# A change to a kernel

A Trainium2 kernel in raw Bass. Each change is traced through the code before it is run; then its result is given, and at the end why.

## The inputs

The reference program's inputs, by name, type and shape:

~~~text
x: float32 [16, 256, 256]
cond_256: float32 [16, 64]
cond_64: float32 [16, 64]
mask_SxS_bk1: bool [256, 256]
L0_cond_input_basis: float32 [64, 256]
L0_cond_mode_to_rank: float32 [64, 64]
L0_cond_output_basis: float32 [64, 256]
L1_cond_Wq: float32 [256, 256]
L1_cond_Wk: float32 [256, 256]
L1_cond_Wv: float32 [256, 256]
L1_cond_Wo: float32 [256, 256]
L1_cond_g1w: float32 [256, 64]
L1_cond_g1b: float32 [256]
L1_cond_b1w: float32 [256, 64]
L1_cond_b1b: float32 [256]
L1_cond_g2w: float32 [256, 64]
L1_cond_g2b: float32 [256]
L1_cond_b2w: float32 [256, 64]
L1_cond_b2b: float32 [256]
L1_cond_gate_w: float32 [1024, 256]
L1_cond_hid_w: float32 [1024, 256]
L1_cond_out_w: float32 [256, 1024]
L2_cond_Wqkv: float32 [768, 256]
L2_cond_bqkv: float32 [768]
L2_cond_Wout: float32 [256, 256]
L2_cond_bout: float32 [256]
L2_cond_Wc1: float32 [256, 320]
L2_cond_bc1: float32 [256]
L2_cond_Wc2: float32 [16, 256]
L2_cond_bc2: float32 [16]
L2_cond_We1: float32 [256, 64]
L2_cond_be1: float32 [256]
L2_cond_We2: float32 [256, 256]
L2_cond_be2: float32 [256]
L2_cond_ln_g: float32 [256]
L2_cond_ln_b: float32 [256]
L3_cond_Wq: float32 [256, 256]
L3_cond_Wk: float32 [256, 256]
L3_cond_Wv: float32 [256, 256]
L3_cond_Wo: float32 [256, 256]
L3_cond_rms_scale: float32 [256]
L3_cond_Wc: float32 [512, 64]
L3_cond_bc: float32 [512]
~~~

## The kernel

This version passes the check below. Parts that the changes do not touch are left out, as marked.

~~~python
from contextlib import ExitStack
import numpy as np
import concourse.bass as bass
from concourse import mybir
F32 = mybir.dt.float32
F32R = mybir.dt.float32r
BF16 = mybir.dt.bfloat16
ALU = mybir.AluOpType
ACT = mybir.ActivationFunctionType
AX = mybir.AxisListType.X
P = 128
NBATCH, S, D = 16, 256, 256
H, HD = 16, 16
TC, DC = S // P, D // P
C = 64
CA = C + 1
FF = 1024
FC = FF // P
HG = 4
NG = H // HG
HW = 32
PBUF = 8
LAYERS = (1, 2, 3)
FI = 0.3 * 0.7
BIG = -1e30
SHIFT = 96
SCORE_ROWS, SHIFTED_ROWS = SHIFT, SHIFT + 2
G1, B1, G2, B2, C1, SPEC, RANK, FIELD, SILU = 0, 2, 4, 6, 8, 10, 11, 12, 14
NV = 15
class Event:
    def __init__(self, sem, per):
        self.sem, self.per = sem, per
    def at(self, b, k):
        return b * self.per + k
class Ring:
    def __init__(self, sem, banks, readers):
        self.banks, self.readers, self.uses = banks, readers, list(readers)
        self.full = Event(sem, len(readers))
    def bank(self, use):
        return self.banks[self.uses.index(use) % 3]
    def wait_filled(self, eng, b, use):
        eng.wait_ge(self.full.sem, self.full.at(b, self.uses.index(use) + 1))
        return self.bank(use)
    def wait_free(self, pe, b, use):
        u = self.uses.index(use)
        if u >= 3:
            event, k = self.readers[self.uses[u - 3]]
            pe.wait_ge(event.sem, event.at(b, k))
        else:
            event, _ = self.readers[self.uses[u::3][-1]]
            pe.wait_ge(event.sem, event.at(b, 0))
        return self.bank(use)
def order_of(layer):
    F, B = "front", "back"
    p = lambda a, b: [(B, "probs", h) for h in range(a, b)]
    out = [(F, "load", 0), (B, "vectors", 0)]
    if layer == 1:
        out += [(F, "spec", 0)] + p(0, 2) + [(F, "rank", 0)] + p(2, 4) + [(F, "cond", 0)] + p(4, 8)
    else:
        out += p(0, 4) + [(F, "stage", 0)] + p(4, 8)
    out += [(B, "pv", 0), (F, "xT", 0)] + p(8, 12) + [(F, "qk", 0), (B, "pv", 1), (F, "v", 0)]
    if layer == 2:
        out += [(F, "coh1", 0)]
    out += p(12, 16) + [(B, "pv", 2), (B, "pv", 3)]
    if layer == 2:
        out += [(F, "coh2", 0), (B, "sumv", 0)]
    out += [(B, "tok", 0), (F, "smax", 0), (F, "smax", 1), (B, "oT", 0), (F, "smax", 2), (F, "smax", 3), (B, "wo", 0)]
    if layer == 1:
        out += [(F, "smax", 4), (F, "smax", 5), (F, "smax", 6), (B, "yT", 0), (F, "smax", 7)]
        for f in range(FC):
            out += [(B, "ffn", f), (F, "smax", 8 + f)]
        out += [(F, "max", 0), (B, "down", 0)]
    elif layer == 2:
        out += [(F, "smax", h) for h in range(4, H)] + [(F, "max", 0)]
    else:
        out += [(F, "smax", h) for h in range(4, H)] + [(B, "mod", 0), (F, "max", 0)]
    return out
def cond_resid_kernel(nc, ins, out):
    with ExitStack() as ctx:
        def sb(name, shape, dt=F32):
            return ctx.enter_context(nc.sbuf_tensor(name, shape, dt))
        def sem(name):
            return ctx.enter_context(nc.semaphore(name))
        banks = [ctx.enter_context(nc.psum_tensor(f"bank{i}", [P, 512], F32)) for i in range(8)]
        o_bank = banks[6:8]
        probs = sb("probs", [P, PBUF, TC, S])
        probs_flat = probs[:, :, :, :].rearrange("p h t s -> p (h t s)")
        class Carver:
            def __init__(self, flat):
                self.flat, self.at = flat, 0
            def __call__(self, shape):
                size = int(np.prod(shape[1:]))
                piece = self.flat[0:shape[0], self.at:self.at + size]
                self.at += size
                if len(shape) == 2:
                    return piece
                names = [f"d{i}" for i in range(len(shape) - 1)]
                return piece.rearrange(f"p ({' '.join(names)}) -> p {' '.join(names)}", **dict(zip(names, shape[1:])))
        setup, ffn = Carver(probs_flat), Carver(probs_flat)
        ot_raw = sb("ot_raw", [P, NG, S])
        setup_more = Carver(ot_raw[:, :, :].rearrange("p g s -> p (g s)"))
        ident = sb("ident", [P, P])
        ident_bf = sb("ident_bf", [P, P], BF16)
        below = setup([C, C])
        ones = sb("ones", [P, P])
# ... lines 106 to 113 left out
        w_basis = sb("w_basis", [P, DC, C])
        w_outb = sb("w_outb", [C, D])
# ... lines 116 to 120 left out
        w_c1 = sb("w_c1", [P, DC, D])
        w_c2 = sb("w_c2", [P, DC, H])
# ... lines 123 to 135 left out
        vp = [sb(f"vp{i}", [P, TC, H, HW]) for i in range(2)]
        coh = [sb(f"coh{i}", [P, TC, H]) for i in range(2)]
        cur_f, cur_b = sb("cur_f", [P, NV]), sb("cur_b", [P, NV])
        x_in, xt_in = sb("x_in", [P, TC, D]), sb("xt_in", [P, DC, S])
        h_spec, h_rank = sb("h_spec", [C, S]), sb("h_rank", [C, S])
        xn = sb("xn", [P, TC, D])
        xt = sb("xt", [P, DC, S])
        qk = sb("qk", [P, 4, S])
        qk_hi, qk_lo = sb("qk_hi", [P, 4, S], F32R), sb("qk_lo", [P, 4, S], F32R)
        rowmax = sb("rowmax", [P, TC, H])
        nm_hi, nm_lo = sb("nm_hi", [H, S], F32R), sb("nm_lo", [H, S], F32R)
        rz = sb("rz", [P, TC, H])
        on = sb("on", [P, TC, D])
# ... lines 149 to 156 left out
        c1t = xt_in
# ... lines 158 to 163 left out
        mtr = sb("mtr", [C, P])
# ... lines 165 to 175 left out
        def ev(name, per):
            return Event(sem(name), per)
        x_loaded, h_spec_ok, h_rank_ok, x1_ok = ev("x_loaded", 32), ev("h_spec_ok", 1), ev("h_rank_ok", 1), ev("x1_ok", 1)
# ... lines 179 to 182 left out
        c1_ok, zz_ok, ez_ok, coh_ok = ev("c1_ok", DC), ev("zz_ok", 1), ev("ez_ok", 1), ev("coh_ok", 3)
        rz_coh, on_field, attn2_ok = ev("rz_coh", TC), ev("on_field", TC), ev("attn2_ok", 1)
        rz_some, attn3_ok, sq3, ms3, inv3 = ev("rz_some", TC), ev("attn3_ok", 1), ev("sq3", TC), ev("ms3", 1), ev("inv3", 1)
        mod_l_ok, mod_ok, mod_sum, stored = ev("mod_l_ok", 1), ev("mod_ok", 2), ev("mod_sum", 4), ev("stored", 16)
        class Layer:
            def __init__(self, n):
# ... lines 189 to 196 left out
                front = {"spec": (h_spec_ok, 1), "rank": (h_rank_ok, 1), "cond": (x1_ok, 1)} if n == 1 else {}
                front |= {"xT": (self.xt, DC), "q": (self.q, 1), "k": (self.k, 1), "v": (self.vp, 1)}
                if n == 2:
                    front |= {"coh1": (c1_ok, DC), "coh2": (zz_ok, 1)}
                front |= {f"s{h}": (self.rowmax, h + 1) for h in range(H)} | {"max": (self.nm, 2)}
                self.front = Ring(sem(f"front_full{n}"), banks[0:3], front)
                back = {f"p{h}": (self.probs, h + 1) for h in range(H)}
                if n == 2:
                    back |= {"sumv": (on_field, TC)}
# ... lines 206 to 211 left out
                self.back = Ring(sem(f"back_full{n}"), banks[3:6], back)
        lay = {n: Layer(n) for n in LAYERS}
        L3 = lay[3]
        def run_layer(eng, L, step):
            order = order_of(L.n)
            def half_step(b, par, front, back):
                for side, what, n in order:
                    if side == "front" and front:
                        step(what, n, b + 1, 1 - par)
                    if side == "back" and back:
                        step(what, n, b, par)
            half_step(-1, 1, True, False)
            half_step(0, 0, True, True)
            half_step(1, 1, True, True)
            with eng.Fori(1, NBATCH // 2 - 1) as j:
                half_step(2 * j, 0, True, True)
                half_step(2 * j + 1, 1, True, True)
            half_step(NBATCH - 2, 0, True, True)
            half_step(NBATCH - 1, 1, False, True)
        def layer_gate(eng, n):
            if n == 1:
                eng.wait_ge(s_setup, 1)
            else:
                eng.wait_ge(lay[n - 1].x_new.sem, NBATCH)
            eng.wait_ge(s_ld[n], 16 * len(loads[n]))
        def rows(name, n):
            return ins[name].rearrange("(a d) -> a d", a=1).to_broadcast([n, ins[name].shape[0]])
# ... lines 239 to 250 left out
        def _(dve):
            count = [0]
            def link(a):
                count[0] += 1
                a.then_inc(s_vch, 1)
                dve.wait_ge(s_vch, count[0])
# ... lines 257 to 332 left out
            for n in LAYERS:
                L = lay[n]
                fr, bk = L.front, L.back
                def step(what, k, b, par):
                    if what == "load":
                        dve.wait_ge(L.xt.sem, L.xt.at(b, 0))
                        if n == 2:
                            dve.wait_ge(c1_ok.sem, c1_ok.at(b, 0))
                        dve.tensor_scalar(cur_f[:], cvec[:, :, b], 1.0, None, ALU.mult).then_inc(L.cur_f.sem, 1)
                    if what == "vectors":
                        if n == 1:
                            dve.wait_ge(yt_ok.sem, yt_ok.at(b, 0))
                        dve.tensor_scalar(cur_b[:], cvec[:, :, b], 1.0, None, ALU.mult).then_inc(L.cur_b.sem, 1)
                    if what == "cond":
                        bank = fr.wait_filled(dve, b, "cond")
                        dve.wait_ge(x_loaded.sem, x_loaded.at(b, 32))
                        dve.tensor_tensor(xres[:, b, :, :], bank[:, :].rearrange("p (t d) -> p t d", t=TC), x_in[:], ALU.add)\
                            .then_inc(x1_ok.sem, 1)
                        mean_square(b, stat, sq1, ms1)
                    if what == "xT" and n == 1:
# ... lines 353 to 355 left out
                    if what == "stage":
                        dve.wait_ge(L.xt.sem, L.xt.at(b, 0))
                        dve.tensor_scalar(xn[:], xres[:, b, :, :], 1.0, None, ALU.mult).then_inc(L.staged.sem, 1)
                    if what == "qk":
                        dve.wait_ge(L.qk_lo.sem, L.qk_lo.at(b, 0))
                        bank = fr.wait_filled(dve, b, "k")
# ... lines 362 to 367 left out
                        dve.wait_ge(L.q.sem, L.q.at(b, 1))
                        dve.wait_ge(L.k.sem, L.k.at(b, 1))
                        if not (isinstance(b, int) and b < 2):
                            dve.wait_ge(L.pv.sem, L.pv.at(b - 1, 0))
                        dve.wait_ge(L.stacked.sem, L.stacked.at(b, 0))
                        dve.tensor_copy(qk_hi[:], qk[:]).then_inc(L.qk_hi.sem, 1)
                    if what == "v" and n == 2:
                        if not (isinstance(b, int) and b < 2):
                            dve.wait_ge(L.pv.sem, L.pv.at(b - 1, 0))
                        bank = fr.wait_filled(dve, b, "v")
                        for t in range(TC):
                            a = dve.tensor_tensor(vp[par][:, t, :, 0:HD], bank[:, t * D:(t + 1) * D].rearrange("p (h d) -> p h d", h=H),
                                                  bv_rows[:, :].rearrange("p (h d) -> p h d", h=H), ALU.add)
                        a.then_inc(L.vp.sem, 1)
                    if what == "coh2":
                        bank = fr.wait_filled(dve, b, "coh2")
                        for t in range(TC):
                            a = dve.tensor_tensor(zz[:, t, :], bank[:, t * H:(t + 1) * H], bc2_rows[:], ALU.add)
                        a.then_inc(zz_ok.sem, 1)
                        dve.wait_ge(ez_ok.sem, ez_ok.at(b, 1))
                        dve.tensor_scalar(coh[par][:], ez[:], 1e-8, 1.0 + 1e-8, ALU.mult, ALU.add).then_inc(coh_ok.sem, 1)
                        dve.wait_ge(coh_ok.sem, coh_ok.at(b, 1))
                        dve.reciprocal(coh[par][:], coh[par][:]).then_inc(coh_ok.sem, 1)
                        dve.wait_ge(coh_ok.sem, coh_ok.at(b, 2))
                        dve.tensor_scalar(coh[par][:], coh[par][:], 1.0 - FI, None, ALU.mult).then_inc(coh_ok.sem, 1)
                    if what == "smax":
                        bank = fr.wait_filled(dve, b, f"s{k}")
                        dve.tensor_reduce(rowmax[:, :, k:k + 1], bank[:, :].rearrange("p (t s) -> p t s", t=TC), AX, ALU.max)\
                            .then_inc(L.rowmax.sem, 1)
                    if what == "max":
                        bank = fr.wait_filled(dve, b, "max")
                        dve.wait_ge(L.shifted.sem, L.shifted.at(b, 0))
                        dve.tensor_scalar(nm_hi[:], bank[0:H, 0:S], -1.0, None, ALU.mult).then_inc(L.nm.sem, 1)
                        dve.wait_ge(L.nm.sem, L.nm.at(b, 1))
                        dve.scalar_tensor_tensor(nm_lo[:], bank[0:H, 0:S], -1.0, nm_hi[:], ALU.mult, ALU.subtract).then_inc(L.nm.sem, 1)
                    if what == "pv" and k % 2 == 1:
                        dve.wait_ge(L.pv.sem, L.pv.at(b, k + 1))
                        dve.tensor_copy(ot_raw[:, k - 1:k + 1, :], o_bank[k // 2][:, :].rearrange("p (g s) -> p g s", g=2)).then_inc(L.o_raw.sem, 1)
                    if what == "tok":
                        for t in range(TC):
# ... lines 408 to 417 left out
                            dve.tensor_tensor(on[:, t, :].rearrange("p (h d) -> p h d", h=H), grid[:, :, 0:HD],
                                              rz[:, t, :].rearrange("p (h a) -> p h a", a=1).to_broadcast([P, H, HD]), ALU.mult)\
                                .then_inc(L.on.sem, 1)
                            if n == 2:
                                dve.wait_ge(L.on.sem, L.on.at(b, t + 1))
                                svb = bk.wait_filled(dve, b, "sumv")
                                dve.scalar_tensor_tensor(on[:, t, :], svb[:, 0:D], cur_b[:, FIELD + t:FIELD + t + 1], on[:, t, :],
                                                         ALU.mult, ALU.add).then_inc(on_field.sem, 1)
                    if what == "wo" and n == 1:
                        bank = bk.wait_filled(dve, b, "wo")
# ... lines 428 to 467 left out
                def mean_square(b, st, sq, ms):
                    dve.wait_ge(sq.sem, sq.at(b, TC))
                    dve.tensor_scalar(st[:, 1, :], st[:, 0, :], 1.0 / D, 1e-6, ALU.mult, ALU.add).then_inc(ms.sem, 1)
# ... lines 471 to 473 left out
        def _(sp):
# ... lines 475 to 479 left out
            def load_layer(n):
                for tile, name in loads[n]:
                    src = ins[name]
                    if len(src.shape) == 1:
                        src = rows(name, P)
                    sp.dma_start(tile[:], src).then_inc(s_ld[n], 16)
            load_layer(1)
            for n in LAYERS:
                L = lay[n]
# ... lines 489 to 492 left out
                def step(what, k, b, par):
                    if what == "load" and n == 1:
                        sp.wait_ge(x1_ok.sem, x1_ok.at(b, 0))
                        sp.wait_ge(s_setup, 1)
                        sp.dma_start(x_in[:], ins["x"][b].rearrange("(t p) d -> p t d", p=P)).then_inc(x_loaded.sem, 16)
                        sp.dma_start(xt_in[:], ins["x_t"][b]).then_inc(x_loaded.sem, 16)
                    if what == "qk":
                        sp.wait_ge(L.qk_hi.sem, L.qk_hi.at(b, 1))
                        for r, (q_part, k_part) in enumerate(((qk_hi, qk_hi), (qk_lo, qk_hi), (qk_hi, qk_lo))):
                            if r == 1:
                                sp.wait_ge(L.qk_lo.sem, L.qk_lo.at(b, 1))
                            for dst, src, c0 in ((qs[par], q_part, 0), (ks[par], k_part, DC)):
                                for c in range(DC):
                                    sp.dma_start(dst[HD * r:HD * (r + 1), 8 * c:8 * c + 8, :].bitcast(F32),
                                                 src[:, c0 + c, :].bitcast(F32)).then_inc(L.stacked.sem, 16)
                    if what == "max":
                        sp.wait_ge(L.nm.sem, L.nm.at(b, 2))
                        for r, part in enumerate((nm_hi, nm_lo)):
                            sp.dma_start(qs[par][SHIFT + r:SHIFT + r + 1, :, :].bitcast(F32),
                                         part[:, :].bitcast(F32)).then_inc(L.shifted.sem, 16)
                    if what == "mod":
                        sp.wait_ge(L3.x_new.sem, L3.x_new.at(b, 1))
                        sp.wait_ge(s_setup, 1)
                        sp.dma_start(out[b].rearrange("(t p) d -> p t d", p=P), xres[:, b, :, :]).then_inc(stored.sem, 16)
# ... lines 517 to 520 left out
        def _(pool):
# ... lines 522 to 536 left out
            for n in LAYERS:
                L = lay[n]
                def step(what, k, b, par):
                    if what == "cond":
                        rsqrt(b, stat, ms1, inv1)
                    if what == "qk":
                        pool.wait_ge(L.qk_hi.sem, L.qk_hi.at(b, 1))
                        pool.wait_ge(L.stacked.sem, L.stacked.at(b, 0))
                        pool.tensor_tensor(qk_lo[:], qk[:], qk_hi[:], ALU.subtract).then_inc(L.qk_lo.sem, 1)
                    if what == "yT":
                        rsqrt(b, statb, ms2, inv2)
                        pool.tensor_tensor(xres[:, b, :, :], xres[:, b, :, :], y[:], ALU.add).then_inc(xy_ok.sem, 1)
                    if what == "wo" and n == 3:
                        pool.wait_ge(mod_ok.sem, mod_ok.at(b, 0))
                        pool.wait_ge(L.cur_b.sem, L.cur_b.at(b, 1))
                        pool.tensor_tensor(mod_l[:], ones[0:CA, :], cur_b[0:CA, SILU:SILU + 1].to_broadcast([CA, P]), ALU.mult).then_inc(mod_l_ok.sem, 1)
                        rsqrt(b, statb, ms3, inv3)
                def rsqrt(b, st, ms, inv):
                    pool.wait_ge(ms.sem, ms.at(b, 1))
                    pool.tensor_tensor(st[:, 2, :], st[:, 1, :], half[:], ALU.pow).then_inc(inv.sem, 1)
# ... lines 557 to 559 left out
        def _(act):
# ... lines 561 to 565 left out
            for n in LAYERS:
                L = lay[n]
                fr, bk = L.front, L.back
                def step(what, k, b, par):
                    if what == "spec":
                        t = fr.wait_filled(act, b, "spec")
                        act.wait_ge(L.cur_f.sem, L.cur_f.at(b, 1))
                        act.activation(h_spec[:], t[0:C, 0:S], ACT.Identity, scale=cur_f[0:C, SPEC:SPEC + 1]).then_inc(h_spec_ok.sem, 1)
                    if what == "rank":
                        t = fr.wait_filled(act, b, "rank")
                        act.activation(h_rank[:], t[0:C, 0:S], ACT.Identity, scale=cur_f[0:C, RANK:RANK + 1]).then_inc(h_rank_ok.sem, 1)
                    if what == "cond":
                        act.wait_ge(x1_ok.sem, x1_ok.at(b, 1))
                        for t in range(TC):
                            act.activation(xn[:, t, :], xres[:, b, t, :], ACT.Square, accum_out=stat[:, 0, t:t + 1]).then_inc(sq1.sem, 1)
                    if what == "xT":
                        bank = fr.wait_filled(act, b, "xT")
# ... lines 583 to 590 left out
                    if what == "qk":
                        act.wait_ge(L.qk_lo.sem, L.qk_lo.at(b, 0))
                        bank = fr.wait_filled(act, b, "q")
# ... lines 594 to 600 left out
                    if what == "v" and n != 2:
                        if not (isinstance(b, int) and b < 2):
                            act.wait_ge(L.pv.sem, L.pv.at(b - 1, 0))
                        bank = fr.wait_filled(act, b, "v")
                        act.copy(vp[par][:, :, :, 0:HD], bank[:, :].rearrange("p (t h d) -> p t h d", t=TC, h=H)).then_inc(L.vp.sem, 1)
                    if what == "coh1":
                        bank = fr.wait_filled(act, b, "coh1")
# ... lines 608 to 645 left out
        def _(pe):
# ... lines 647 to 679 left out
            for n in LAYERS:
                L = lay[n]
                fr, bk = L.front, L.back
                w = wqkvo[n]
                def outputs_first(bank, weights, acts):
                    for c in range(DC):
                        for i in range(DC):
                            m = pe.matmul(bank[:, c * S:(c + 1) * S], weights[:, i, c * P:(c + 1) * P], acts[:, i, :],
                                          start=(i == 0), stop=(i == DC - 1))
                    return m
                def tokens_first(bank, acts, weights, n_in=DC, width=D):
                    for t in range(TC):
                        for i in range(n_in):
                            m = pe.matmul(bank[:, t * width:(t + 1) * width], acts[:, i, t * P:(t + 1) * P], weights[:, i, :],
                                          start=(i == 0), stop=(i == n_in - 1))
                    return m
                def transposes(bank, src):
                    for c in range(DC):
                        for t in range(TC):
                            m = pe.transpose(bank[:, c * S + t * P:c * S + (t + 1) * P], src[:, t, c * P:(c + 1) * P], ident[:])
                    return m
                def step(what, k, b, par):
                    if what == "spec":
                        pe.wait_ge(x_loaded.sem, x_loaded.at(b, 32))
                        fr.wait_free(pe, b, "spec")
                        for c in range(DC):
                            m = pe.matmul(fr.bank("spec")[0:C, 0:S], w_basis[:, c, :], xt_in[:, c, :], start=(c == 0), stop=(c == DC - 1))
                        m.then_inc(fr.full.sem, 1)
                    if what == "rank":
                        pe.wait_ge(h_spec_ok.sem, h_spec_ok.at(b, 1))
                        fr.wait_free(pe, b, "rank")
                        pe.matmul(fr.bank("rank")[:, 0:S], mtr[:], h_spec[:], start=True, stop=True).then_inc(fr.full.sem, 1)
                    if what == "cond":
                        pe.wait_ge(h_rank_ok.sem, h_rank_ok.at(b, 1))
                        fr.wait_free(pe, b, "cond")
                        for t in range(TC):
                            m = pe.matmul(fr.bank("cond")[:, t * D:(t + 1) * D], h_rank[:, t * P:(t + 1) * P], w_outb[:], start=True, stop=True)
                        m.then_inc(fr.full.sem, 1)
                    if what == "xT":
# ... lines 719 to 722 left out
                        fr.wait_free(pe, b, "xT")
                        transposes(fr.bank("xT"), xn).then_inc(fr.full.sem, 1)
                    if what == "qk":
                        pe.wait_ge(L.xt.sem, L.xt.at(b, 2))
                        for i, use in enumerate("qk"):
                            fr.wait_free(pe, b, use)
                            outputs_first(fr.bank(use), w[:, i], xt).then_inc(fr.full.sem, 1)
                    if what == "v":
                        fr.wait_free(pe, b, "v")
                        tokens_first(fr.bank("v"), xt, w[:, 2]).then_inc(fr.full.sem, 1)
                    if what == "coh1":
                        fr.wait_free(pe, b, "coh1")
                        outputs_first(fr.bank("coh1"), w_c1, xt).then_inc(fr.full.sem, 1)
                    if what == "coh2":
                        pe.wait_ge(c1_ok.sem, c1_ok.at(b, 2))
                        fr.wait_free(pe, b, "coh2")
                        tokens_first(fr.bank("coh2"), c1t, w_c2, width=H).then_inc(fr.full.sem, 1)
                    if what == "smax":
                        if k == 0:
                            pe.wait_ge(L.stacked.sem, L.stacked.at(b, 16 * 12))
                        fr.wait_free(pe, b, f"s{k}")
                        bank = fr.bank(f"s{k}")
# ... lines 745 to 749 left out
                        m.then_inc(fr.full.sem, 1)
                    if what == "max":
                        pe.wait_ge(L.rowmax.sem, L.rowmax.at(b, H))
                        fr.wait_free(pe, b, "max")
                        for t in range(TC):
                            m = pe.transpose(fr.bank("max")[0:H, t * P:(t + 1) * P], rowmax[:, t, :], ident[:])
                        m.then_inc(fr.full.sem, 1)
# ... lines 757 to 767 left out
                    if what == "pv":
# ... lines 769 to 772 left out
                        for c in range(TC):
                            for i in range(HG):
                                h = HG * k + i
                                m = pe.matmul(o_bank[k // 2][HW * i:HW * (i + 1), (k % 2) * S:(k % 2 + 1) * S], vp[par][:, c, h, :],
                                              probs[:, h % PBUF, c, :], start=(c == 0), stop=(c == TC - 1))
                        m.then_inc(L.pv.sem, 1)
                    if what == "sumv":
                        bk.wait_free(pe, b, "sumv")
                        for c in range(TC):
                            m = pe.matmul(bk.bank("sumv")[:, 0:D], ones[:], vp[par][:, c, :, 0:HD], start=(c == 0), stop=(c == TC - 1))
                        m.then_inc(bk.full.sem, 1)
                    if what == "tok":
                        pe.wait_ge(L.o_raw.sem, L.o_raw.at(b, 2))
                        for t in range(TC):
                            bk.wait_free(pe, b, f"tok{t}")
# ... lines 788 to 794 left out
                        transposes(bk.bank("oT"), on).then_inc(bk.full.sem, 1)
# ... lines 796 to 798 left out
                        tokens_first(bk.bank("wo"), ot, w[:, 3]).then_inc(bk.full.sem, 1)
# ... lines 800 to 802 left out
                        transposes(bk.bank("yT"), yn).then_inc(bk.full.sem, 1)
# ... lines 804 to 815 left out
                        tokens_first(bk.bank("down"), hm, w_down, n_in=FC).then_inc(bk.full.sem, 1)
# ... lines 817 to 819 left out
                        pe.matmul(bk.bank("mod")[:, :], mod_l[:], w_mod[:], start=True, stop=True).then_inc(bk.full.sem, 1)
                layer_gate(pe, n)
                run_layer(pe, L, step)
def chunked(a):
    return np.ascontiguousarray(a.reshape(-1, P, a.shape[1]).transpose(1, 0, 2))
def by_dim(a):
    return a.reshape(*a.shape[:-1], 2, 8, HD).swapaxes(-1, -2).reshape(a.shape)
def position_table():
    pos = np.arange(S, dtype=np.float32)
    inv = np.float32(10000.0) ** np.repeat(np.arange(0, D, 2, dtype=np.float32) / np.float32(D), 2)
    return np.sin(pos[:, None] / inv[None, :]).astype(np.float32)
# ... lines 831 to 861 left out
def kernel(**inputs):
# ... lines 863 to 866 left out
    for name, a in layouts({k: np.asarray(a) for k, a in inputs.items()}).items():
        a = np.ascontiguousarray(a)
        arrays[f"in_{name}"] = a
        ins[name] = nc.dram_tensor(f"in_{name}", a.shape, mybir.dt.from_np(a.dtype), kind="ExternalInput").ap()
    out = nc.dram_tensor("out", (NBATCH, S, D), F32, kind="ExternalOutput").ap()
# ... lines 872 to 875 left out
~~~

## The check

Each version is built for the chip and then run in the instruction-level simulator with its race detector on. The run must end, and the outputs must be finite and agree with the reference within bounds. A version can fail by a data race, a semaphore race, a deadlock, NaN or inf, wrong values, a read of memory that it has not written, or a refusal by the build. The simulator fills memory that was never written with NaN and refuses most reads of bytes that still belong to an earlier tile.

## Change 1, to the kernel above

~~~diff
--- before.py
+++ after.py
@@ -37,43 +37,65 @@
         self.banks, self.readers, self.uses = banks, readers, list(readers)
         self.full = Event(sem, len(readers))
     def bank(self, use):
-        return self.banks[self.uses.index(use) % 3]
+        return self.banks[self.uses.index(use) % len(self.banks)]
     def wait_filled(self, eng, b, use):
         eng.wait_ge(self.full.sem, self.full.at(b, self.uses.index(use) + 1))
         return self.bank(use)
     def wait_free(self, pe, b, use):
-        u = self.uses.index(use)
-        if u >= 3:
-            event, k = self.readers[self.uses[u - 3]]
+        u, n = self.uses.index(use), len(self.banks)
+        if u >= n:
+            event, k = self.readers[self.uses[u - n]]
             pe.wait_ge(event.sem, event.at(b, k))
         else:
-            event, _ = self.readers[self.uses[u::3][-1]]
+            event, _ = self.readers[self.uses[u::n][-1]]
             pe.wait_ge(event.sem, event.at(b, 0))
         return self.bank(use)
 def order_of(layer):
-    F, B = "front", "back"
-    p = lambda a, b: [(B, "probs", h) for h in range(a, b)]
-    out = [(F, "load", 0), (B, "vectors", 0)]
+    out = []
+    def add(side, what, first=0, end=None):
+        out.extend((side, what, n) for n in range(first, first + 1 if end is None else end))
+    maxima_here = 10 if layer == 1 else 12
+    between = {1: ("spec",), 4: ("rank",), 7: ("cond",), 13: ("xT",)} if layer == 1 else {1: ("stage",), 6: ("xT",)}
+    add("head", "load")
+    add("back", "vectors")
+    for h in range(H):
+        add("back", "probs", h)
+        for what in between.get(h, ()):
+            add("head", what)
+        if h >= H - maxima_here:
+            add("middle", "smax", h - (H - maxima_here))
+        if h % HG == 1 and h > HG:
+            add("back", "pv", h // HG - 1)
+    add("back", "pv", NG - 1)
     if layer == 1:
-        out += [(F, "spec", 0)] + p(0, 2) + [(F, "rank", 0)] + p(2, 4) + [(F, "cond", 0)] + p(4, 8)
+        add("back", "tok")
+        add("head", "qk")
+        add("head", "split")
+        add("back", "oT")
+        add("head", "v")
+        add("back", "wo")
+        add("middle", "smax", maxima_here, H)
+        add("back", "yT")
+        add("middle", "max")
+        add("back", "ffn", 0, FC)
+        add("back", "down")
     else:
-        out += p(0, 4) + [(F, "stage", 0)] + p(4, 8)
-    out += [(B, "pv", 0), (F, "xT", 0)] + p(8, 12) + [(F, "qk", 0), (B, "pv", 1), (F, "v", 0)]
-    if layer == 2:
-        out += [(F, "coh1", 0)]
-    out += p(12, 16) + [(B, "pv", 2), (B, "pv", 3)]
-    if layer == 2:
-        out += [(F, "coh2", 0), (B, "sumv", 0)]
-    out += [(B, "tok", 0), (F, "smax", 0), (F, "smax", 1), (B, "oT", 0), (F, "smax", 2), (F, "smax", 3), (B, "wo", 0)]
-    if layer == 1:
-        out += [(F, "smax", 4), (F, "smax", 5), (F, "smax", 6), (B, "yT", 0), (F, "smax", 7)]
-        for f in range(FC):
-            out += [(B, "ffn", f), (F, "smax", 8 + f)]
-        out += [(F, "max", 0), (B, "down", 0)]
-    elif layer == 2:
-        out += [(F, "smax", h) for h in range(4, H)] + [(F, "max", 0)]
-    else:
-        out += [(F, "smax", h) for h in range(4, H)] + [(B, "mod", 0), (F, "max", 0)]
+        add("middle", "smax", maxima_here, H)
+        if layer == 2:
+            add("back", "sumv")
+        add("back", "tok")
+        add("middle", "max")
+        add("head", "qk")
+        add("head", "split")
+        add("back", "oT")
+        add("head", "v")
+        if layer == 2:
+            add("head", "coh1")
+        add("back", "wo")
+        if layer == 2:
+            add("head", "coh2")
+        else:
+            add("back", "mod")
     return out
 def cond_resid_kernel(nc, ins, out):
     with ExitStack() as ctx:
@@ -194,12 +216,13 @@
                 self.rowmax, self.nm, self.shifted = ev(f"rowmax{n}", H), ev(f"nm{n}", 2), ev(f"shifted{n}", 32)
                 self.probs, self.pv, self.o_raw = ev(f"probs{n}", H), ev(f"pv{n}", NG), ev(f"o_raw{n}", 2)
                 self.rz, self.on, self.ot, self.x_new = ev(f"rz{n}", TC), ev(f"on{n}", TC), ev(f"ot{n}", 1), ev(f"x_new{n}", 1)
-                front = {"spec": (h_spec_ok, 1), "rank": (h_rank_ok, 1), "cond": (x1_ok, 1)} if n == 1 else {}
-                front |= {"xT": (self.xt, DC), "q": (self.q, 1), "k": (self.k, 1), "v": (self.vp, 1)}
+                head = {"spec": (h_spec_ok, 1), "rank": (h_rank_ok, 1), "cond": (x1_ok, 1)} if n == 1 else {}
+                head |= {"xT": (self.xt, DC), "q": (self.q, 1), "k": (self.k, 1), "v": (self.vp, 1)}
                 if n == 2:
-                    front |= {"coh1": (c1_ok, DC), "coh2": (zz_ok, 1)}
-                front |= {f"s{h}": (self.rowmax, h + 1) for h in range(H)} | {"max": (self.nm, 2)}
-                self.front = Ring(sem(f"front_full{n}"), banks[0:3], front)
+                    head |= {"coh1": (c1_ok, DC), "coh2": (zz_ok, 1)}
+                self.head = Ring(sem(f"head_full{n}"), banks[0:2], head)
+                middle = {f"s{h}": (self.rowmax, h + 1) for h in range(H)} | {"max": (self.nm, 2)}
+                self.middle = Ring(sem(f"middle_full{n}"), banks[2:4], middle)
                 back = {f"p{h}": (self.probs, h + 1) for h in range(H)}
                 if n == 2:
                     back |= {"sumv": (on_field, TC)}
@@ -209,25 +232,25 @@
                     back |= {"yT": (yt_ok, DC)} | {f"ffn{f}": (hm_ok, f + 1) for f in range(FC)} | {"down": (self.x_new, 1)}
                 if n == 3:
                     back |= {"mod": (mod_ok, 2)}
-                self.back = Ring(sem(f"back_full{n}"), banks[3:6], back)
+                self.back = Ring(sem(f"back_full{n}"), banks[4:6], back)
         lay = {n: Layer(n) for n in LAYERS}
         L3 = lay[3]
         def run_layer(eng, L, step):
             order = order_of(L.n)
-            def half_step(b, par, front, back):
+            def phase(b, par, *sides):
                 for side, what, n in order:
-                    if side == "front" and front:
-                        step(what, n, b + 1, 1 - par)
-                    if side == "back" and back:
-                        step(what, n, b, par)
-            half_step(-1, 1, True, False)
-            half_step(0, 0, True, True)
-            half_step(1, 1, True, True)
+                    if side in sides:
+                        ahead = ("back", "middle", "head").index(side)
+                        step(what, n, b + ahead, (par + ahead) % 2)
+            phase(-2, 0, "head")
+            phase(-1, 1, "head", "middle")
+            phase(0, 0, "head", "middle", "back")
+            phase(1, 1, "head", "middle", "back")
             with eng.Fori(1, NBATCH // 2 - 1) as j:
-                half_step(2 * j, 0, True, True)
-                half_step(2 * j + 1, 1, True, True)
-            half_step(NBATCH - 2, 0, True, True)
-            half_step(NBATCH - 1, 1, False, True)
+                phase(2 * j, 0, "head", "middle", "back")
+                phase(2 * j + 1, 1, "head", "middle", "back")
+            phase(NBATCH - 2, 0, "middle", "back")
+            phase(NBATCH - 1, 1, "back")
         def layer_gate(eng, n):
             if n == 1:
                 eng.wait_ge(s_setup, 1)
@@ -332,7 +355,7 @@
             dve.tensor_copy(fs[:, 0:1], fs[:, 1:2]).then_inc(s_setup, 1)
             for n in LAYERS:
                 L = lay[n]
-                fr, bk = L.front, L.back
+                hd, md, bk = L.head, L.middle, L.back
                 def step(what, k, b, par):
                     if what == "load":
                         dve.wait_ge(L.xt.sem, L.xt.at(b, 0))
@@ -344,7 +367,7 @@
                             dve.wait_ge(yt_ok.sem, yt_ok.at(b, 0))
                         dve.tensor_scalar(cur_b[:], cvec[:, :, b], 1.0, None, ALU.mult).then_inc(L.cur_b.sem, 1)
                     if what == "cond":
-                        bank = fr.wait_filled(dve, b, "cond")
+                        bank = hd.wait_filled(dve, b, "cond")
                         dve.wait_ge(x_loaded.sem, x_loaded.at(b, 32))
                         dve.tensor_tensor(xres[:, b, :, :], bank[:, :].rearrange("p (t d) -> p t d", t=TC), x_in[:], ALU.add)\
                             .then_inc(x1_ok.sem, 1)
@@ -358,13 +381,14 @@
                         dve.tensor_scalar(xn[:], xres[:, b, :, :], 1.0, None, ALU.mult).then_inc(L.staged.sem, 1)
                     if what == "qk":
                         dve.wait_ge(L.qk_lo.sem, L.qk_lo.at(b, 0))
-                        bank = fr.wait_filled(dve, b, "k")
+                        bank = hd.wait_filled(dve, b, "k")
                         if n == 2:
                             for c in range(DC):
                                 a = dve.tensor_scalar(qk[:, DC + c, :], bank[:, c * S:(c + 1) * S], bqk[:, DC + c:DC + c + 1], None, ALU.add)
                         else:
                             a = dve.tensor_copy(qk[:, DC:2 * DC, :], bank[:, :].rearrange("p (c s) -> p c s", c=DC))
                         a.then_inc(L.k.sem, 1)
+                    if what == "split":
                         dve.wait_ge(L.q.sem, L.q.at(b, 1))
                         dve.wait_ge(L.k.sem, L.k.at(b, 1))
                         if not (isinstance(b, int) and b < 2):
@@ -374,13 +398,13 @@
                     if what == "v" and n == 2:
                         if not (isinstance(b, int) and b < 2):
                             dve.wait_ge(L.pv.sem, L.pv.at(b - 1, 0))
-                        bank = fr.wait_filled(dve, b, "v")
+                        bank = hd.wait_filled(dve, b, "v")
                         for t in range(TC):
                             a = dve.tensor_tensor(vp[par][:, t, :, 0:HD], bank[:, t * D:(t + 1) * D].rearrange("p (h d) -> p h d", h=H),
                                                   bv_rows[:, :].rearrange("p (h d) -> p h d", h=H), ALU.add)
                         a.then_inc(L.vp.sem, 1)
                     if what == "coh2":
-                        bank = fr.wait_filled(dve, b, "coh2")
+                        bank = hd.wait_filled(dve, b, "coh2")
                         for t in range(TC):
                             a = dve.tensor_tensor(zz[:, t, :], bank[:, t * H:(t + 1) * H], bc2_rows[:], ALU.add)
                         a.then_inc(zz_ok.sem, 1)
@@ -391,11 +415,11 @@
                         dve.wait_ge(coh_ok.sem, coh_ok.at(b, 2))
                         dve.tensor_scalar(coh[par][:], coh[par][:], 1.0 - FI, None, ALU.mult).then_inc(coh_ok.sem, 1)
                     if what == "smax":
-                        bank = fr.wait_filled(dve, b, f"s{k}")
+                        bank = md.wait_filled(dve, b, f"s{k}")
                         dve.tensor_reduce(rowmax[:, :, k:k + 1], bank[:, :].rearrange("p (t s) -> p t s", t=TC), AX, ALU.max)\
                             .then_inc(L.rowmax.sem, 1)
                     if what == "max":
-                        bank = fr.wait_filled(dve, b, "max")
+                        bank = md.wait_filled(dve, b, "max")
                         dve.wait_ge(L.shifted.sem, L.shifted.at(b, 0))
                         dve.tensor_scalar(nm_hi[:], bank[0:H, 0:S], -1.0, None, ALU.mult).then_inc(L.nm.sem, 1)
                         dve.wait_ge(L.nm.sem, L.nm.at(b, 1))
@@ -496,7 +520,7 @@
                         sp.wait_ge(s_setup, 1)
                         sp.dma_start(x_in[:], ins["x"][b].rearrange("(t p) d -> p t d", p=P)).then_inc(x_loaded.sem, 16)
                         sp.dma_start(xt_in[:], ins["x_t"][b]).then_inc(x_loaded.sem, 16)
-                    if what == "qk":
+                    if what == "split":
                         sp.wait_ge(L.qk_hi.sem, L.qk_hi.at(b, 1))
                         for r, (q_part, k_part) in enumerate(((qk_hi, qk_hi), (qk_lo, qk_hi), (qk_hi, qk_lo))):
                             if r == 1:
@@ -539,7 +563,7 @@
                 def step(what, k, b, par):
                     if what == "cond":
                         rsqrt(b, stat, ms1, inv1)
-                    if what == "qk":
+                    if what == "split":
                         pool.wait_ge(L.qk_hi.sem, L.qk_hi.at(b, 1))
                         pool.wait_ge(L.stacked.sem, L.stacked.at(b, 0))
                         pool.tensor_tensor(qk_lo[:], qk[:], qk_hi[:], ALU.subtract).then_inc(L.qk_lo.sem, 1)
@@ -565,21 +589,21 @@
                            accum_out=fs[:, 6:7]).then_inc(s_act0, 1)
             for n in LAYERS:
                 L = lay[n]
-                fr, bk = L.front, L.back
+                hd, md, bk = L.head, L.middle, L.back
                 def step(what, k, b, par):
                     if what == "spec":
-                        t = fr.wait_filled(act, b, "spec")
+                        t = hd.wait_filled(act, b, "spec")
                         act.wait_ge(L.cur_f.sem, L.cur_f.at(b, 1))
                         act.activation(h_spec[:], t[0:C, 0:S], ACT.Identity, scale=cur_f[0:C, SPEC:SPEC + 1]).then_inc(h_spec_ok.sem, 1)
                     if what == "rank":
-                        t = fr.wait_filled(act, b, "rank")
+                        t = hd.wait_filled(act, b, "rank")
                         act.activation(h_rank[:], t[0:C, 0:S], ACT.Identity, scale=cur_f[0:C, RANK:RANK + 1]).then_inc(h_rank_ok.sem, 1)
                     if what == "cond":
                         act.wait_ge(x1_ok.sem, x1_ok.at(b, 1))
                         for t in range(TC):
                             act.activation(xn[:, t, :], xres[:, b, t, :], ACT.Square, accum_out=stat[:, 0, t:t + 1]).then_inc(sq1.sem, 1)
                     if what == "xT":
-                        bank = fr.wait_filled(act, b, "xT")
+                        bank = hd.wait_filled(act, b, "xT")
                         for c in range(DC):
                             src = bank[:, c * S:(c + 1) * S]
                             if n == 1:
@@ -590,7 +614,7 @@
                             a.then_inc(L.xt.sem, 1)
                     if what == "qk":
                         act.wait_ge(L.qk_lo.sem, L.qk_lo.at(b, 0))
-                        bank = fr.wait_filled(act, b, "q")
+                        bank = hd.wait_filled(act, b, "q")
                         if n == 2:
                             for c in range(DC):
                                 a = act.activation(qk[:, c, :], bank[:, c * S:(c + 1) * S], ACT.Identity,
@@ -601,10 +625,10 @@
                     if what == "v" and n != 2:
                         if not (isinstance(b, int) and b < 2):
                             act.wait_ge(L.pv.sem, L.pv.at(b - 1, 0))
-                        bank = fr.wait_filled(act, b, "v")
+                        bank = hd.wait_filled(act, b, "v")
                         act.copy(vp[par][:, :, :, 0:HD], bank[:, :].rearrange("p (t h d) -> p t h d", t=TC, h=H)).then_inc(L.vp.sem, 1)
                     if what == "coh1":
-                        bank = fr.wait_filled(act, b, "coh1")
+                        bank = hd.wait_filled(act, b, "coh1")
                         for c in range(DC):
                             act.activation(c1t[:, c, :], bank[:, c * S:(c + 1) * S], ACT.Tanh,
                                            bias=cur_f[:, C1 + c:C1 + c + 1]).then_inc(c1_ok.sem, 1)
@@ -679,7 +703,7 @@
             m.then_inc(s_pe0, 1)
             for n in LAYERS:
                 L = lay[n]
-                fr, bk = L.front, L.back
+                hd, md, bk = L.head, L.middle, L.back
                 w = wqkvo[n]
                 def outputs_first(bank, weights, acts):
                     for c in range(DC):
@@ -701,59 +725,59 @@
                 def step(what, k, b, par):
                     if what == "spec":
                         pe.wait_ge(x_loaded.sem, x_loaded.at(b, 32))
-                        fr.wait_free(pe, b, "spec")
+                        hd.wait_free(pe, b, "spec")
                         for c in range(DC):
-                            m = pe.matmul(fr.bank("spec")[0:C, 0:S], w_basis[:, c, :], xt_in[:, c, :], start=(c == 0), stop=(c == DC - 1))
-                        m.then_inc(fr.full.sem, 1)
+                            m = pe.matmul(hd.bank("spec")[0:C, 0:S], w_basis[:, c, :], xt_in[:, c, :], start=(c == 0), stop=(c == DC - 1))
+                        m.then_inc(hd.full.sem, 1)
                     if what == "rank":
                         pe.wait_ge(h_spec_ok.sem, h_spec_ok.at(b, 1))
-                        fr.wait_free(pe, b, "rank")
-                        pe.matmul(fr.bank("rank")[:, 0:S], mtr[:], h_spec[:], start=True, stop=True).then_inc(fr.full.sem, 1)
+                        hd.wait_free(pe, b, "rank")
+                        pe.matmul(hd.bank("rank")[:, 0:S], mtr[:], h_spec[:], start=True, stop=True).then_inc(hd.full.sem, 1)
                     if what == "cond":
                         pe.wait_ge(h_rank_ok.sem, h_rank_ok.at(b, 1))
-                        fr.wait_free(pe, b, "cond")
-                        for t in range(TC):
-                            m = pe.matmul(fr.bank("cond")[:, t * D:(t + 1) * D], h_rank[:, t * P:(t + 1) * P], w_outb[:], start=True, stop=True)
-                        m.then_inc(fr.full.sem, 1)
+                        hd.wait_free(pe, b, "cond")
+                        for t in range(TC):
+                            m = pe.matmul(hd.bank("cond")[:, t * D:(t + 1) * D], h_rank[:, t * P:(t + 1) * P], w_outb[:], start=True, stop=True)
+                        m.then_inc(hd.full.sem, 1)
                     if what == "xT":
                         if n == 1:
                             pe.wait_ge(xn_ok.sem, xn_ok.at(b, 2))
                         else:
                             pe.wait_ge(L.staged.sem, L.staged.at(b, 1))
-                        fr.wait_free(pe, b, "xT")
-                        transposes(fr.bank("xT"), xn).then_inc(fr.full.sem, 1)
+                        hd.wait_free(pe, b, "xT")
+                        transposes(hd.bank("xT"), xn).then_inc(hd.full.sem, 1)
                     if what == "qk":
                         pe.wait_ge(L.xt.sem, L.xt.at(b, 2))
                         for i, use in enumerate("qk"):
-                            fr.wait_free(pe, b, use)
-                            outputs_first(fr.bank(use), w[:, i], xt).then_inc(fr.full.sem, 1)
+                            hd.wait_free(pe, b, use)
+                            outputs_first(hd.bank(use), w[:, i], xt).then_inc(hd.full.sem, 1)
                     if what == "v":
-                        fr.wait_free(pe, b, "v")
-                        tokens_first(fr.bank("v"), xt, w[:, 2]).then_inc(fr.full.sem, 1)
+                        hd.wait_free(pe, b, "v")
+                        tokens_first(hd.bank("v"), xt, w[:, 2]).then_inc(hd.full.sem, 1)
                     if what == "coh1":
-                        fr.wait_free(pe, b, "coh1")
-                        outputs_first(fr.bank("coh1"), w_c1, xt).then_inc(fr.full.sem, 1)
+                        hd.wait_free(pe, b, "coh1")
+                        outputs_first(hd.bank("coh1"), w_c1, xt).then_inc(hd.full.sem, 1)
                     if what == "coh2":
                         pe.wait_ge(c1_ok.sem, c1_ok.at(b, 2))
-                        fr.wait_free(pe, b, "coh2")
-                        tokens_first(fr.bank("coh2"), c1t, w_c2, width=H).then_inc(fr.full.sem, 1)
+                        hd.wait_free(pe, b, "coh2")
+                        tokens_first(hd.bank("coh2"), c1t, w_c2, width=H).then_inc(hd.full.sem, 1)
                     if what == "smax":
                         if k == 0:
                             pe.wait_ge(L.stacked.sem, L.stacked.at(b, 16 * 12))
-                        fr.wait_free(pe, b, f"s{k}")
-                        bank = fr.bank(f"s{k}")
+                        md.wait_free(pe, b, f"s{k}")
+                        bank = md.bank(f"s{k}")
                         for t in range(TC):
                             m = pe.matmul(bank[:, t * S:(t + 1) * S], qs[par][0:SCORE_ROWS, k, t * P:(t + 1) * P], ks[par][0:SCORE_ROWS, k, :],
                                           start=True, stop=(n != 3))
                             if n == 3:
                                 m = pe.matmul(bank[:, t * S:(t + 1) * S], ident_bf[:], big_q[:, t, :], start=False, stop=True)
-                        m.then_inc(fr.full.sem, 1)
+                        m.then_inc(md.full.sem, 1)
                     if what == "max":
                         pe.wait_ge(L.rowmax.sem, L.rowmax.at(b, H))
-                        fr.wait_free(pe, b, "max")
-                        for t in range(TC):
-                            m = pe.transpose(fr.bank("max")[0:H, t * P:(t + 1) * P], rowmax[:, t, :], ident[:])
-                        m.then_inc(fr.full.sem, 1)
+                        md.wait_free(pe, b, "max")
+                        for t in range(TC):
+                            m = pe.transpose(md.bank("max")[0:H, t * P:(t + 1) * P], rowmax[:, t, :], ident[:])
+                        m.then_inc(md.full.sem, 1)
                     if what == "probs":
                         if k == 0:
                             pe.wait_ge(L.shifted.sem, L.shifted.at(b, 32))
~~~

### Trace

1. The hunks, in order.
 - `Ring.bank` and `Ring.wait_free`: the constant 3 becomes `len(self.banks)`.
 - `order_of`: rewritten with three sides, head, middle and back, and a new step name `split`.
 - `Layer`: the front ring becomes `head` on banks 0-1 and `middle` on banks 2-3. `back` shrinks from banks 3-5 to banks 4-5.
 - `run_layer`: head works on batch b+2, middle on b+1, back on b, with parity `(par + ahead) % 2`.
 - DVE, SP, Pool: the hi/lo split moves from `qk` to `split`. It touches `qk_hi`, `qk_lo`, `qs`, `ks`, `stacked`.
 - DVE, Act, PE: `fr` becomes `hd` or `md`.

2. Batch coverage. `phase(-2)` runs head 0. `phase(-1, 1)` runs head 1 with parity (1+2)%2 = 1 and middle 0 with parity 0. Phases 0 and 1 run heads 2 and 3. The loop with j = 1..6 covers b = 2..13, so heads 4..15. Phase 14 runs middle 15 and back 14, and phase 15 runs back 15. Every side sees 0..15 once, in order, with parity b mod 2.

3. Does head b+2 overwrite `qs[par]` or `ks[par]` while back b reads them? For batch b+2 the DVE split waits `L.pv.at(b - 1, 0)`, which is 4(b+1), so all pv of batch b. `add("back", "pv", NG - 1)` precedes `split` in each layer's order, so that count is reachable. PE issues the last probs score matmul before the last pv, and the Trainium skill's TensorE page says matmuls complete in program order. SP's DMAs wait `qk_hi`, which follows that wait. Batches 0 and 1 skip the wait, and nobody has read their buffers before. Safe.

4. Does `vp[par]` hold? For layers 1 and 3 Act waits the same pv count. In layer 2 `sumv` also reads `vp[par]` for batch b, but DVE meets `bk.wait_filled(dve, b, "sumv")` inside `tok`, before its step `v`. No overwrite there.

5. `stacked`: can increments for b+2 overtake PE's wait for b+1? PE waits 192(b+2) at smax 0. Split of b+2 needs the k bank filled, which PE issues after that smax in the same phase, also in phase -1. `qk_lo` and `qk_hi` wait `stacked.at(b, 0)` as before. `rowmax` and `nm_*` keep their waits: smax 0 of the next batch fills only after the max transposes on PE, and `nm_hi` waits `shifted.at(b, 0)`. Ordered.

6. Head ring. Layer 1 uses are spec 0, rank 1, cond 2, xT 3, q 4, k 5, v 6. Cond waits spec's reader, xT waits rank's, q waits cond's `x1_ok`, k waits xT's `xt`, v waits q's. Each reader sits in an earlier or the same step and needs nothing later. Layer 2 uses are xT 0, q 1, k 2, v 3, coh1 4, coh2 5. Coh1 waits k and coh2 waits v. Spec and xT of the next batch wait the last even-indexed use. No cycle.

7. Middle ring: s0..s15 are indices 0..15 and max is 16, on bank 2. s2 waits `rowmax` 1, max waits s14's count 15, and s0 of the next batch waits max's `nm` count 2. DVE produces each maximum without a later fill. No cycle.

8. Back ring in layer 1, two banks: p0..p15 are 0..15. p2 waits p0's `probs`. With the token uses next, tok0 (16) waits p14 and tok1 (17) waits p15; both probabilities are already made before pv. The ffn uses wait for the use two earlier, whose reader `(hm_ok, f + 1)` counts one f at a time. The order of pv 0 after h=5, pv 1 after h=9 and pv 2 after h=13 frees the eight `probs` slots before heads 8 and 12 need them. The Act side of these steps is left out, so its exact waits rest on unseen lines. No fault shows in layer 1.

9. Back ring in layer 2. The printed lines are `back = {f"p{h}": ...}` followed by `back |= {"sumv": (on_field, TC)}`. So `sumv` has index 16 and the count of its reader is 2. The lines that add the token uses are left out. PE calls `bk.wait_free(pe, b, f"tok{t}")`, so keys tok0 and tok1 exist, and they are inserted after `sumv`. PE's order is sumv, then tok with t = 0, 1, and `wait_filled` counts by index, so a consistent ring has tok0 at 17 and tok1 at 18.

10. What does tok1 wait for with two banks? u = 18 and n = 2, so `self.readers[self.uses[u - n]]` is the reader of index 16: `sumv`, giving `(on_field, 2)`. PE therefore waits `on_field` ≥ 2b + 2 before tok1. With three banks tok1 waited on index 15, which is p15, and index 19 (oT) was the one that waited on `sumv`.

11. Can `on_field` reach 2 before tok1 is filled? In DVE's `tok` loop, each t computes `on[:, t, :]` from `grid` and `rz[:, t, :]`, then waits `L.on.at(b, t + 1)` and issues the `scalar_tensor_tensor` that increments `on_field` once. The lines binding `grid` are left out. PE's per-t use `tok{t}` and the per-token divide show that `grid` for t = 1 is the tok1 bank. So the second increment needs tok1's output.

12. Batch 0 of layer 2 by hand. PE: sumv fills bank index 0 of the ring; tok0 (17, other bank) waits p15 and fills. DVE: t = 0 gives `on` = 1, then `on_field` = 1. PE at tok1 waits `on_field` ≥ 2. DVE at t = 1 waits for the tok1 fill. Neither moves. No other engine's printed line increments `on_field`, and PE is in order, so nothing behind tok1 can help.

13. Does anything fail before that? `coh[par]` for b+2 is written at `coh2`, after `tok` of b on the same engine; the reader lines are partly left out. `c1t = xt_in` becomes writable after the layer gate, when every spec has finished. PSUM banks change owner between layers only after `x_new` reaches 16. PE in-order completion covers `xt` between coh1 and the next xT. None yields an earlier failure in the printed lines.

14. Weighing: the cycle of steps 10 to 12 does not depend on timing; it holds on every schedule, at the first back batch of layer 2. Layer 1 appears to run through. The remaining uncertainty is the unseen placement of tok0 and tok1, which the PE order all but fixes. The forecast is that the run stops with PE waiting on `on_field` and DVE waiting on the back ring's fill count.

Verdict before the run: it deadlocks (chance of passing: 4 in 100).

### Result

The version deadlocked.

~~~text
DeadlockException: Deadlock detected!
simulate(): machine quiescent with 21 timeline(s) still parked — deadlock:
  core 0 I-1248: parked on SemWait { wait: SyncWait { sync_type: semaphore, id: 192, ant_name: Some("back_full2"), wait_mode: sem_ge_imm, wait_value: Some(19), wait_reg: None }, receive_overhead_ns: 7 }
  core 0 I-2765: parked on SemWait { wait: SyncWait { sync_type: semaphore, id: 181, ant_name: Some("nm2"), wait_mode: sem_ge_imm, wait_value: Some(4), wait_reg: None }, receive_overhead_ns: 0 }
  core 0 I-3162: parked on SemWait { wait: SyncWait { sync_type: semaphore, id: 177, ant_name: Some("qk_hi2"), wait_mode: sem_ge_imm, wait_value: Some(3), wait_reg: None }, receive_overhead_ns: 8 }
  core 0 I-4151: parked on SemWait { wait: SyncWait { sync_type: semaphore, id: 190, ant_name: Some("head_full2"), wait_mode: sem_ge_imm, wait_value: Some(14), wait_reg: None }, receive_overhead_ns: 8 }
[cut]
~~~

## Trying a fix

Step 12 found it: I-1248 parks on `back_full2` at 19, DVE's batch-0 wait for tok1, index 18. With two banks, `sumv` must follow both token uses in the ring and in PE's order, so that it reuses tok0's bank after `L.on` reaches 1.

~~~diff
--- before.py
+++ after.py
@@ -82,7 +82,7 @@
     else:
         add("middle", "smax", maxima_here, H)
+        add("back", "tok")
         if layer == 2:
             add("back", "sumv")
-        add("back", "tok")
         add("middle", "max")
         add("head", "qk")
@@ -226,5 +226,5 @@
                 back = {f"p{h}": (self.probs, h + 1) for h in range(H)}
                 if n == 2:
-                    back |= {"sumv": (on_field, TC)}
+                    back |= {f"tok{t}": (self.on, t + 1) for t in range(TC)} | {"sumv": (on_field, TC)}
                 back |= {"tok0": (self.on, 1), "tok1": (self.on, 2), "oT": (self.ot, 1)}
                 back |= {"wo": ((y_ok, attn2_ok, attn3_ok)[n - 1], 1)}
~~~

The ring becomes tok0 16, tok1 17, sumv 18. Tok1 waits for p15, and `sumv` for tok0's reader, which DVE completes before it needs `sumv`. A later dictionary update keeps these key positions even if it replaces their readers. DVE's wait for `sumv` still precedes the overwrite of `vp`. The risk is the left-out token readers and the rest of layers 2 and 3, which the stop hid; their printed order shows no other cycle. Chance of passing: 85 in 100.

The patched version passed the check.

The pass confirms in the simulator that the cycle, which only layer 2 has, is cured; the patched version was not run on a chip. It gives up filling `sumv` before the tokens. "`sumv` must follow both token uses" is too strong: after tok0 alone, tok1 at 18 would wait for tok0's reader. The messages shown name no engine, and PE's wait for `on_field` is not among them; that 19 is the fill of tok1, which DVE reads in `tok`, follows from the ring's indices. The token readers are not left out after all: an unchanged line of the patch prints `"tok0": (self.on, 1), "tok1": (self.on, 2)`. The lines that bind `grid` stay left out.

## Why change 1 failed

The rule comes from the code: `Ring.wait_free` makes a use at index `len(self.banks)` or above wait for the reader of the use that many places earlier, and that reader must be able to finish without the new use or anything PE issues after it. With three banks tok1 waited for p15, which protected the passing kernel. A chip would hang too: the Trainium skill's page on debugging hangs names unsatisfiable semaphore waits as a cause.

The trace in hindsight. The forecast before the run of change 1 was right. Steps 9 to 12 decided it, step 10 with 18 - 2 = 16. The printed wait for 19 agrees with the index of tok1 that step 9 inferred while the line that adds it was left out.

Step 3 is false at "nobody has read their buffers before": that holds in layer 1 only. In layers 2 and 3 the previous layer has read the same `qs` and `ks`, and PE's `layer_gate`, waiting for `x_new` ≥ 16, orders the new fills after it.

Step 8 is false where the ffn uses wait on "`(hm_ok, f + 1)`": ffn0 follows yT in the printed keys, so ffn1 waits for yT, and ffn0 waits for the use before yT, which is wo by the unchanged lines of the patch. From ffn2 on the reader is that of f - 2. The probs waits of that step rested on unseen lines.

The first stop left layer 3 untested; the patched version ran through it and passed.

To carry over. When a ring of PSUM banks is made shorter or its uses change places, recompute for each use whose reader it now waits for, and check whether that reader's full count needs this same fill or anything the filling engine issues after it, as when one reader counts once per token and the tokens are themselves uses of the ring.
